# A change to a kernel

A Trainium2 kernel in raw Bass. Each change is traced through the code before it is run; then its result is given, and at the end why.

## The kernel

This version passes the check below. Parts that the changes do not touch are left out, as marked.

~~~python
from contextlib import ExitStack
import concourse.bass as bass
import numpy as np
from concourse import mybir
F32 = mybir.dt.float32
ALU = mybir.AluOpType
ACT = mybir.ActivationFunctionType
AX = mybir.AxisListType
P = 128
B = 2
N = 1024
D = 128
H = 16
DH = 64
NT = N // P
TT = B * NT
T = B * N
NP = H // 2
INNER = H * DH
BANK = 512
# ... lines 21 to 23 left out
class Core:
# ... lines 25 to 32 left out
    def signals(self, names):
        out = []
        for n in names.split():
            if n not in self.named:
                self.named[n] = self.ctx.enter_context(self.nc.semaphore(n))
            out.append(self.named[n])
        return out
    def clear_signals(self):
        nums = sorted(s.num for s in self.named.values())
# ... lines 42 to 47 left out
def modulation(core, name, ident, mod, gate_a, gate_b, bias_row):
    nc, ins = core.nc, core.ins
    cond_in, trans_ready, condT_ready, modulated, gates_done, act_step, dve_step = core.signals(
        "cond_in trans_ready condT_ready modulated gates_done act_step dve_step")
    core.clear_signals()
    with ExitStack() as c:
        sb = lambda n, s: core.sbuf(c, n, s)
        W = sb("mod_w", [P, 6 * D])
        cT = sb("mod_cT", [P, B])
        e = sb("mod_e", [P, B])
        cb = sb("mod_cb", [P, B, P])
        t1 = sb("mod_t1", [P, 2 * B * D])
        t2 = sb("mod_t2", [P, 2 * B * D])
        t3 = sb("mod_t3", [P, 2 * B * D])
# ... lines 62 to 65 left out
        def _(sp):
            sp.dma_start(W[:, :], ins[name + "_wmod"]).then_inc(cond_in, 16)
            with nc.allow_non_contiguous_dma(reason="256 values"):
# ... lines 69 to 75 left out
        def _(dve):
# ... lines 77 to 79 left out
            nc.vector.reciprocal(e[:, :], e[:, :]).then_inc(dve_step, 1)
# ... lines 81 to 83 left out
            nc.vector.tensor_copy(cb[:, :, :], cT[:, :].unsqueeze(2).to_broadcast([P, B, P])).then_inc(condT_ready, 1)
# ... lines 85 to 108 left out
            half = B * D
            nc.vector.tensor_copy(gate_a[:, :, :], t1[:, 0:half].rearrange("p (b d) -> p b d", b=B)).then_inc(dve_step, 1)
            nc.vector.tensor_copy(gate_b[:, :, :], t1[:, half:2 * half].rearrange("p (b d) -> p b d", b=B)).then_inc(dve_step, 1)
        @block.tensor
        def _(pe):
# ... lines 114 to 117 left out
            for g, k in enumerate((2, 5)):
                for b in range(B):
                    at = (g * B + b) * D
                    last = nc.tensor.matmul(ps_g[:, at:at + D], cb[:, b, :], W[:, D * k:D * k + D],
                                            start=(g == 0 and b == 0), stop=True, skip_group_check=True)
            last.then_inc(modulated, 1)
def layer_norm(core, X, xT, ident, expo, shift, scale, bias_row):
    nc = core.nc
    dve_step, powered, normed, xhatT, evac = core.signals("dve_step powered normed xhatT evac")
    core.clear_signals()
    with ExitStack() as c:
# ... lines 129 to 135 left out
        def _(dve):
# ... lines 137 to 140 left out
            nc.vector.tensor_tensor(xc[:, :, :], X[:, :, :], m[:, :].unsqueeze(2).to_broadcast([P, TT, D]),
# ... lines 142 to 149 left out
            nc.vector.tensor_tensor(xc[:, :, :], xc[:, :, :], v[:, :].unsqueeze(2).to_broadcast([P, TT, D]),
                                    op=ALU.mult).then_inc(normed, 1)
            if bias_row is not None:
                for b in range(B):
                    rows = X[:, b * NT:(b + 1) * NT, :]
                    nc.vector.tensor_tensor(rows, rows, bias_row[:, b, :].unsqueeze(1).to_broadcast([P, NT, D]),
# ... lines 156 to 162 left out
        def _(pool):
            pool.wait_ge(dve_step, 6)
            nc.gpsimd.tensor_tensor(v[:, :], v[:, :], expo[:, 0:1].to_broadcast([P, TT]), op=ALU.pow).then_inc(powered, 1)
        @block.tensor
        def _(pe):
            pe.wait_ge(normed, 1)
            for i in range(TT // 4):
                for j in range(4):
                    last = nc.tensor.transpose(ps[i][:, j * P:(j + 1) * P], xc[:, 4 * i + j, :], ident[:, :])
# ... lines 172 to 179 left out
def project_qkv(core, layer, b, xT, w_qkv, qT, kT, V, ident, expo, extra):
    nc = core.nc
    (x_copied, qk_made, v_made, v_out, squared, summed, powered, qk_ready, qkT_made, qkT_out,
     dve_step, pool_step) = core.signals(
        "x_copied qk_made v_made v_out squared summed powered qk_ready qkT_made qkT_out dve_step pool_step")
    core.clear_signals()
    with ExitStack() as c:
        sb = lambda n, s: core.sbuf(c, n, s)
        xs = sb("qkv_x", [P, P])
        sq = sb("qkv_sq", [P, 2 * INNER])
        qk = sb("qkv_qk", [P, 2 * INNER])
        rn = sb("qkv_rn", [P, 2 * H])
        U = core.psum(c, "qkv_u", 2 * INNER)
        Z = core.psum(c, "qkv_z", 2 * INNER)
        block = c.enter_context(nc.Block())
        heads = lambda t: t[:, :].rearrange("p (h d) -> p h d", d=DH)
        halves = lambda t: t[:, :].rearrange("p (h s d) -> p h s d", s=2, d=DH // 2)
        @block.gpsimd
        def _(pool):
            with pool.Fori(0, NT) as t:
                pool.wait_ge(v_made, t + 1)
                nc.gpsimd.tensor_copy(xs[:, :], xT[:, bass.ts(t + b * NT, P)]).then_inc(x_copied, 1)
                if layer == 0:
                    pool.wait_ge(summed, t + 1)
                    nc.gpsimd.tensor_tensor(rn[:, :], rn[:, :], expo[:, 0:1].to_broadcast([P, 2 * H]),
                                            op=ALU.pow).then_inc(pool_step, 1)
                    pool.wait_ge(pool_step, t + 1)
                    nc.gpsimd.tensor_tensor(rn[:, 0:H], rn[:, 0:H], extra[:, :], op=ALU.mult).then_inc(powered, 1)
        @block.tensor
        def _(pe):
            pe.sem_inc(v_made, 1)
            pe.sem_inc(qkT_made, 1)
            with pe.Fori(0, NT) as t:
                pe.wait_ge(x_copied, t + 1)
                pe.wait_ge(qk_ready, t + 1)
                for j in range(4):
                    last = nc.tensor.matmul(U[:, j * BANK:(j + 1) * BANK], xs[:, :], w_qkv[:, j * BANK:(j + 1) * BANK],
                                            start=True, stop=True)
                last.then_inc(qk_made, 1)
                pe.wait_ge(qkT_out, 4 * t + 4)
                for j in range(2):
                    last = nc.tensor.matmul(Z[:, j * BANK:(j + 1) * BANK], xs[:, :],
                                            w_qkv[:, (4 + j) * BANK:(5 + j) * BANK], start=True, stop=True)
                last.then_inc(v_made, 1)
                pe.wait_ge(v_out, 2 * t + 2)
                pe.wait_ge(qk_ready, t + 2)
                for j in range(2 * NP):
                    last = nc.tensor.transpose(Z[:, j * P:(j + 1) * P], qk[:, j * P:(j + 1) * P], ident[:, :])
                last.then_inc(qkT_made, 1)
        @block.scalar
        def _(act):
            act.sem_inc(qkT_out, 4)
            with act.Fori(0, NT) as t:
                if layer == 0:
                    act.wait_ge(qk_made, t + 1)
                    nc.scalar.activation(sq[:, :], U[:, :], ACT.Square).then_inc(squared, 1)
                act.wait_ge(v_made, t + 2)
                for j in range(2):
                    nc.scalar.activation(V[:, bass.ds(t, 1), j * (H // 2):(j + 1) * (H // 2), 0:DH],
                                         Z[:, j * BANK:(j + 1) * BANK].rearrange("p (a h d) -> p a h d", a=1, d=DH),
                                         ACT.Copy).then_inc(v_out, 1)
                act.wait_ge(qkT_made, t + 2)
                for j, dst in enumerate((qT, kT)):
                    for s in range(2):
                        nc.scalar.activation(dst[:, 4 * s:4 * s + 4, bass.ts(t, P)],
                                             Z[:, (2 * j + s) * BANK:(2 * j + s + 1) * BANK].rearrange("p (a q) -> p a q", q=P),
                                             ACT.Copy).then_inc(qkT_out, 1)
        @block.vector
        def _(dve):
            dve.sem_inc(qk_ready, 1)
            with dve.Fori(0, NT) as t:
                if layer == 0:
                    dve.wait_ge(squared, t + 1)
                    nc.vector.tensor_reduce(rn[:, :], heads(sq), axis=AX.X, op=ALU.add).then_inc(dve_step, 1)
                    dve.wait_ge(dve_step, t + 1)
                    nc.vector.tensor_scalar(rn[:, :], rn[:, :], 1e-24, None, op0=ALU.max).then_inc(summed, 1)
                    dve.wait_ge(powered, t + 1)
                    dve.wait_ge(qkT_made, t + 1)
                    nc.vector.tensor_tensor(heads(qk), heads(U), rn[:, :].unsqueeze(2).to_broadcast([P, 2 * H, DH]),
                                            op=ALU.mult).then_inc(qk_ready, 1)
                else:
                    cos, sin = extra
                    dve.wait_ge(qk_made, t + 1)
                    u, s, o = halves(U), halves(sq), halves(qk)
                    half = DH // 2
                    tab = lambda x: x[:, bass.ds(t, 1), :].to_broadcast([P, 2 * H, half])
                    nc.vector.tensor_tensor(s[:, :, 0, :], u[:, :, 1, :], tab(sin), op=ALU.mult).then_inc(dve_step, 1)
                    nc.vector.tensor_tensor(s[:, :, 1, :], u[:, :, 0, :], tab(sin), op=ALU.mult).then_inc(dve_step, 1)
                    dve.wait_ge(qkT_made, t + 1)
                    nc.vector.tensor_tensor(o[:, :, 0, :], u[:, :, 0, :], tab(cos), op=ALU.mult).then_inc(dve_step, 1)
                    nc.vector.tensor_tensor(o[:, :, 1, :], u[:, :, 1, :], tab(cos), op=ALU.mult).then_inc(dve_step, 1)
                    dve.wait_ge(dve_step, 6 * t + 4)
                    nc.vector.tensor_tensor(o[:, :, 0, :], o[:, :, 0, :], s[:, :, 0, :], op=ALU.subtract).then_inc(dve_step, 1)
                    nc.vector.tensor_tensor(o[:, :, 1, :], o[:, :, 1, :], s[:, :, 1, :], op=ALU.add).then_inc(dve_step, 1)
                    dve.wait_ge(dve_step, 6 * t + 6)
# ... lines 275 to 308 stand in the diff
                last.then_inc(scores_made, 1)
            def transpose(i, h):
                pe.wait_ge(probs_made, i * H + h + 1)
                for half, done, out in ((0, probsT_a, a_out), (1, probsT_b, b_out)):
                    pe.wait_ge(out, i * H + h + 1)
                    for j in range(4):
# ... lines 315 to 338 stand in the diff
                                            start=(j == 0), stop=(j == NP - 1))
# ... lines 340 to 358 stand in the diff
                        project(i - 1, i * H + h)
                        pe.wait_ge(x_step, i)
            pe.sem_inc(scores_made, 1)
# ... lines 362 to 372 stand in the diff
            def biggest(i, h):
# ... lines 374 to 398 stand in the diff
                dve.wait_ge(x_step, i + 1)
                row = X[:, bass.ds(i + b * NT, 1), :]
# ... lines 401 to 460 stand in the diff
        "loaded logits_made act_step dve_step pick_made counts_made w_made wT_made wT_out stored")
    core.clear_signals()
    with ExitStack() as c:
        sb = lambda n: core.sbuf(c, n, [P, TT, E0])
        small = lambda n: core.sbuf(c, n, [P, TT])
        Wr = core.sbuf(c, "wr", [P, E0])
        rev = core.sbuf(c, "rev", [P, E0])
        reset = core.sbuf(c, "reset", [P, 2 * E0 * TT])
        p, e, q = sb("r_p"), sb("r_e"), sb("r_q")
        m, s, r, top, top2 = small("r_m"), small("r_s"), small("r_r"), small("r_t1"), small("r_t2")
        OH = core.sbuf(c, "r_oh", [P, 2 * E0, TT])
        RK = core.sbuf(c, "r_rk", [P, 2 * E0, TT])
        TO = core.sbuf(c, "r_to", [P, 2 * E0, TT])
        w = sb("r_w")
        wT = core.sbuf(c, "r_wT", [E0, T])
        psl = core.psum(c, "r_l", TT * E0)
        psc = core.psum(c, "r_c", 2 * E0 * TT)
        pst = core.psum(c, "r_tot", 2 * E0 * TT)
        psw = core.psum(c, "r_wt", T)
        block = c.enter_context(nc.Block())
        wide = lambda t: t[:, :].unsqueeze(2).to_broadcast([P, TT, E0])
        revb = rev[:, :].unsqueeze(1).to_broadcast([P, TT, E0])
        pick = lambda k: OH[:, k * E0:(k + 1) * E0, :].rearrange("p e t -> p t e")
        flat = lambda t: t[:, :, :].rearrange("p g t -> p (g t)")
        @block.sync
        def _(sp):
            sp.dma_start(Wr[:, :], ins["L0_ffn_Wr"]).then_inc(loaded, 16)
            sp.dma_start(rev[:, :], ins["const_rev"].to_broadcast([P, E0])).then_inc(loaded, 16)
            sp.dma_start(reset[:, :], ins["const_reset"][:, 0:2 * E0 * TT].to_broadcast([P, 2 * E0 * TT])).then_inc(loaded, 16)
            sp.wait_ge(wT_out, 4)
            sp.dma_start(wts_dram[0:E0, :], wT[:, :]).then_inc(stored, 16)
            sp.wait_ge(stored, 16)
        @block.tensor
        def _(pe):
            pe.wait_ge(loaded, 48)
            for t in range(TT):
                last = nc.tensor.matmul(psl[:, t * E0:(t + 1) * E0], xT[:, t * P:(t + 1) * P], Wr[:, :],
                                        start=(t == 0), stop=True, skip_group_check=True)
            last.then_inc(logits_made, 1)
            pe.wait_ge(pick_made, 2)
            nc.tensor.matmul(psc[:, :], tri[:, :], flat(OH), start=True, stop=True)
            nc.tensor.matmul(pst[:, :], ones[:, :], flat(OH), start=True, stop=True).then_inc(counts_made, 1)
            pe.wait_ge(w_made, 1)
            for t in range(TT):
                last = nc.tensor.transpose(psw[0:E0, t * P:(t + 1) * P], w[:, t, :], ident[:, :])
                if t % 4 == 3:
                    last.then_inc(wT_made, 1)
        @block.scalar
        def _(act):
            act.wait_ge(dve_step, 2)
            nc.scalar.activation(e[:, :, :], e[:, :, :], ACT.Exp).then_inc(act_step, 1)
            for j in range(4):
                act.wait_ge(wT_made, j + 1)
                nc.scalar.activation(wT[:, j * BANK:(j + 1) * BANK], psw[0:E0, j * BANK:(j + 1) * BANK],
                                     ACT.Copy).then_inc(wT_out, 1)
        @block.vector
        def _(dve):
            done = 0
            dve.wait_ge(loaded, 48)
            def then(ins_):
                nonlocal done
                ins_.then_inc(dve_step, 1)
                done += 1
                dve.wait_ge(dve_step, done)
            dve.wait_ge(logits_made, 1)
            l = psl[:, :].rearrange("p (t e) -> p t e", e=E0)
            then(nc.vector.tensor_reduce(m[:, :], l, axis=AX.X, op=ALU.max))
            then(nc.vector.tensor_tensor(e[:, :, :], l, wide(m), op=ALU.subtract))
            dve.wait_ge(act_step, 1)
            then(nc.vector.tensor_reduce(s[:, :], e[:, :, :], axis=AX.X, op=ALU.add))
            then(nc.vector.reciprocal(r[:, :], s[:, :]))
            then(nc.vector.tensor_tensor(p[:, :, :], e[:, :, :], wide(r), op=ALU.mult))
            for k, best in enumerate((top, top2)):
# ... lines 534 to 538 left out
                nc.vector.sem_inc(pick_made, 1)
# ... lines 540 to 542 left out
            then(nc.vector.reciprocal(r[:, :], s[:, :]))
# ... lines 544 to 554 left out
            nc.vector.sem_inc(w_made, 1)
def experts_first(core, X, xT, wts_dram, ident, gate_fm):
    nc, ins = core.nc, core.ins
    FC, RING = F0 // P, 4
    (base_in, w_in0, w_in1, base_made, h_made, g_made, gw_made, down_made, y_out, yT_made, x_done) = core.signals(
        "base_in w_in0 w_in1 base_made h_made g_made gw_made down_made y_out yT_made x_done")
# ... lines 561 to 564 left out
    with ExitStack() as c:
# ... lines 566 to 577 left out
        def _(sp):
            sp.dma_start(b2[:, :], ins["L0_ffn_b2"]).then_inc(base_in, 16)
            sp.dma_start(wT[:, :], wts_dram[0:E0, :]).then_inc(base_in, 16)
            with sp.Fori(0, E0 // 2) as i:
                for s in range(2):
# ... lines 583 to 585 left out
                    with nc.allow_non_contiguous_dma(reason="512 values"):
                        sp.dma_start(b1[s][:, :], ins["L0_ffn_b1"][bass.ds(e, 1), :].rearrange("e (c p) -> p (e c)", p=P)).then_inc(w_in[s], 16)
                    sp.dma_start(W2[s][:, :, :], ins["L0_ffn_W2"][bass.ds(e, 1), :, :].rearrange("e (c p) d -> p (e c) d", p=P)).then_inc(w_in[s], 16)
                    sp.dma_start(WB[s][:, :], wts_dram[bass.ds(e, 1), :].to_broadcast([P, T])).then_inc(w_in[s], 16)
        @block.tensor
        def _(pe):
# ... lines 592 to 605 left out
            pe.sem_inc(down_made, 2 * U)
# ... lines 607 to 615 left out
            for j in range(NJ):
                pe.wait_ge(y_out, j + 1)
                for t in range(4):
                    at = j * BANK + t * P
                    last = nc.tensor.transpose(Hp[j][:, t * P:(t + 1) * P], yT[:, at:at + P], ident[:, :])
                last.then_inc(yT_made, 1)
        @block.scalar
        def _(act):
            act.sem_inc(g_made, RING)
# ... lines 625 to 634 left out
        def _(dve):
# ... lines 636 to 645 left out
            add_transposed(nc, dve, X, Y, yT, Hp, gate_fm, y_out, yT_made, x_done)
def add_transposed(nc, dve, X, Y, yT, back, gate_fm, y_out, yT_made, x_done):
    for j in range(T // BANK):
        b = j * BANK // N
        nc.vector.tensor_scalar(yT[:, j * BANK:(j + 1) * BANK], Y[j][:, :], gate_fm[:, b:b + 1], None,
                                op0=ALU.mult).then_inc(y_out, 1)
    for j in range(T // BANK):
        dve.wait_ge(yT_made, j + 1)
        rows = X[:, 4 * j:4 * j + 4, :]
        nc.vector.tensor_tensor(rows, rows, back[j][:, :].rearrange("p (t d) -> p t d", d=D), op=ALU.add).then_inc(x_done, 1)
def prepare_second(core, ident, guT, dnT, rwT, sgT, suT, sdT):
    nc, ins = core.nc, core.ins
    loaded, banked, out_made = core.signals("loaded banked out_made")
    core.clear_signals()
    NPAIR = E1 // 2
    with ExitStack() as c:
# ... lines 662 to 667 left out
        Z = [core.psum(c, "z", BANK) for _ in range(4)]
# ... lines 669 to 692 left out
        def _(pe):
            pe.wait_ge(loaded, 96)
            for n, (src, _) in enumerate(batches):
                if n >= 4:
                    pe.wait_ge(out_made, sum(copies[:n - 3]))
                for j, x in enumerate(src):
                    x = x.rearrange("p a i -> p (a i)") if len(x.shape) == 3 else x
                    rows = x.shape[0]
                    last = nc.tensor.transpose(Z[n % 4][:, j * P:j * P + rows], x, ident[0:rows, 0:rows])
                last.then_inc(banked, 1)
        @block.vector
        def _(dve):
            for n, (_, dst) in enumerate(batches):
                dve.wait_ge(banked, n + 1)
                for to, view in dst:
                    nc.vector.tensor_copy(to, view(Z[n % 4])).then_inc(out_made, 1)
def route_second(core, xT, wts_dram, ident, tri, ones, rwT):
    nc, ins = core.nc, core.ins
    (loaded, logits_made, act_step, dve_step, pick_made, counts_made, w_made, wT_made, wT_out, stored) = core.signals(
# ... lines 712 to 714 left out
    with ExitStack() as c:
        sb = lambda n: core.sbuf(c, n, [P, TT, E1])
# ... lines 717 to 720 left out
        score, v, gt, eq, rk = sb("score"), sb("v"), sb("gt"), sb("eq"), sb("rk")
# ... lines 722 to 724 left out
        w = sb("w")
# ... lines 726 to 731 left out
        wide = lambda t: t[:, :].unsqueeze(2).to_broadcast([P, TT, E1])
# ... lines 733 to 735 left out
        def _(sp):
            sp.dma_start(bias[:, :], ins["L1_ffn_e_score_correction_bias"].rearrange("(a e) -> a e", a=1).to_broadcast([P, E1])).then_inc(loaded, 16)
            sp.dma_start(reset_t[:, :], ins["const_reset"].to_broadcast([P, W])).then_inc(loaded, 16)
            sp.dma_start(reset_e[:, :], ins["const_reset_e"].to_broadcast([P, W])).then_inc(loaded, 16)
# ... lines 740 to 743 left out
        def _(pe):
# ... lines 745 to 752 left out
            for t in range(TT):
                last = nc.tensor.transpose(psw[0:E1, t * P:(t + 1) * P], w[:, t, :], ident[:, :])
# ... lines 755 to 757 left out
        def _(act):
            act.wait_ge(logits_made, 1)
            nc.scalar.activation(flat(score), psl[:, :], ACT.Sigmoid).then_inc(act_step, 1)
            for j in range(4):
                act.wait_ge(wT_made, j + 1)
                nc.scalar.activation(wT[:, j * BANK:(j + 1) * BANK], psw[0:E1, j * BANK:(j + 1) * BANK],
                                     ACT.Copy).then_inc(wT_out, 1)
        @block.vector
        def _(dve):
# ... lines 767 to 774 left out
            then(nc.vector.tensor_tensor(v[:, :, :], score[:, :, :], bias[:, :].unsqueeze(1).to_broadcast([P, TT, E1]), op=ALU.add))
# ... lines 776 to 779 left out
            eighth = top[:, :, TOP1 - 1:TOP1].to_broadcast([P, TT, E1])
# ... lines 781 to 788 left out
            nc.vector.sem_inc(pick_made, 1)
# ... lines 790 to 792 left out
            then(nc.vector.reciprocal(r[:, :], s[:, :]))
# ... lines 794 to 801 left out
            nc.vector.sem_inc(w_made, 1)
def experts_second(core, X, xT, wts_dram, ident, gate_fm, guT, dnT, sgT, suT, sdT):
    nc = core.nc
    (wb_in0, wb_in1, g_made, u_made, g_cut, u_cut, u_scaled, silu_made, prod_made, down_made, y_out, yT_made, x_done) = core.signals(
        "wb_in0 wb_in1 g_made u_made g_cut u_cut u_scaled silu_made prod_made down_made y_out yT_made x_done")
# ... lines 807 to 809 left out
    with ExitStack() as c:
# ... lines 811 to 819 left out
        def _(sp):
            for m in range(NPAIR):
                if m >= 2:
                    sp.wait_ge(u_scaled, (m - 1) * NJ)
                for e in range(2):
                    sp.dma_start(WB[m % 2][e * I1:(e + 1) * I1, :],
                                 wts_dram[2 * m + e:2 * m + e + 1, :].to_broadcast([I1, T])).then_inc(wb_in[m % 2], 16)
        @block.tensor
        def _(pe):
# ... lines 829 to 848 left out
            for j in range(NJ):
                pe.wait_ge(y_out, j + 1)
                for t in range(4):
                    at = j * BANK + t * P
                    last = nc.tensor.transpose((Gp + Up)[j][:, t * P:(t + 1) * P], yT[:, at:at + P], ident[:, :])
                last.then_inc(yT_made, 1)
        @block.vector
        def _(dve):
# ... lines 857 to 883 left out
            add_transposed(nc, dve, X, Y, yT, Gp + Up, gate_fm, y_out, yT_made, x_done)
# ... lines 885 to 893 left out
ORIGIN = N - P + P // 2 + NG
TABLE = ORIGIN + P
HID = 2 * H
def kerple_tables(core, kron1, kron2, hid_tab, score_tab, V):
    nc, ins = core.nc, core.ins
    zeroed, loaded, act_step, dve_step, tab_made, multiplied, done = core.signals(
        "zeroed loaded act_step dve_step tab_made multiplied done")
    core.clear_signals()
    with ExitStack() as c:
# ... lines 903 to 914 left out
        def _(dve):
            for t in zero:
                nc.vector.memset(t[:, :], 0.0).then_inc(zeroed, 1)
            nc.vector.memset(V[:, :, :, DH:DH + 1], 1.0).then_inc(zeroed, 1)
# ... lines 919 to 960 left out
        def _(pe):
            pe.wait_ge(tab_made, 1)
            for at in range(0, TABLE, BANK):
                w = min(BANK, TABLE - at)
                last = nc.tensor.matmul(ps[:, at:at + w], w1k[0:64, :], dist[0:64, at:at + w], start=True, stop=True)
            last.then_inc(multiplied, 1)
def refined_attention(core, b, X, arena, kT, V, w_out, ident, gate, q_dram, kron1, kron2, hid_tab, score_tab):
# ... lines 968 to 970 left out
    f_in = core.signals(names)
    (q_saved, q_in, s_made, s_out_act, s_out_dve, h_made, hid_made, gelu_made, r_made, kerple_added, f_made, max_made,
     p_made, z_made, z_out_act, z_out_dve, pv_made, o_inv, o_normed, oT_made, oT_out, y_made, x_step, x_done, o_step) = core.signals(
        "q_saved q_in s_made s_out_act s_out_dve h_made hid_made gelu_made r_made kerple_added f_made max_made "
        "p_made z_made z_out_act z_out_dve pv_made o_inv o_normed oT_made oT_out y_made x_step x_done o_step")
    core.clear_signals()
    DV = DH + 1
# ... lines 978 to 980 left out
    units = [(i, g, at, min(BANK, (i + 1) * P - at)) for i in range(NT) for g in range(NG) for at in range(0, (i + 1) * P, BANK)]
    first_unit = [next(n for n, u in enumerate(units) if u[0] == i) for i in range(NT)] + [len(units)]
    first_z = [i * (i + 1) // 2 for i in range(NT + 1)]
    with ExitStack() as c:
        qs = core.sbuf(c, "qs", [P, NP, P])
        work = core.sbuf(c, "work", [P, SLOTS, N])
# ... lines 987 to 996 left out
        on = work[:, 4, :]
        oT = work[:, 0, :]
# ... lines 999 to 1002 left out
        O = lambda k: bank(4 + k)
        y = bank(7)
        @block.sync
        def _(sp):
            sp.dma_start(q_dram[:, :], arena[:, 0:NP * N]).then_inc(q_saved, 16)
            sp.wait_ge(q_saved, 16)
            for i in range(NT):
# ... lines 1010 to 1012 left out
                sp.dma_start(qs[:, :, :], q_dram.rearrange("p (a n) -> p a n", a=NP)[:, :, i * P:(i + 1) * P]).then_inc(q_in, 16)
# ... lines 1014 to 1026 left out
        def _(pe):
            def hidden(n):
                i, g, at, w = units[n]
                if n >= 2:
                    pe.wait_ge(hid_made, 2 * (n - 1))
                for a in range(QA):
                    last = nc.tensor.matmul(hp(n, a)[:, 0:w], kron1[a][:, :], F[:, g, at:at + w], start=True, stop=True)
                last.then_inc(h_made, 1)
            def refine(n):
                i, g, at, w = units[n]
# ... lines 1037 to 1043 left out
            def transpose(m, i, jb):
                for k in range(4):
                    if jb == 0:
                        pe.wait_ge(p_made, NG * i + 4 * k + 4)
                    if m and k % 2:
                        pe.wait_ge(z_out_act, 2 * (m - 1) + k // 2 + 1)
                    elif m:
                        pe.wait_ge(z_out_dve, 2 * (m - 1) + k // 2 + 1)
                    for g in range(4 * k, 4 * k + 4):
                        last = nc.tensor.transpose(bank(k)[:, (g % 4) * P:(g % 4 + 1) * P], F[:, g, jb * P:(jb + 1) * P], ident[:, :])
                    last.then_inc(z_made, 1)
            def values(m, i, jb):
                pe.wait_ge(z_out_dve, 2 * m + 2)
                pe.wait_ge(z_out_act, 2 * m + 2)
                for k, (lo, cnt) in enumerate(OBANKS):
                    for h in range(lo, lo + cnt):
                        last = nc.tensor.matmul(O(k)[:, (h - lo) * DV:(h - lo + 1) * DV], pT(m)[:, h * P:(h + 1) * P], V[:, jb, h, :],
                                                start=(jb == 0 and h == lo), stop=(jb == i), skip_group_check=True)
                last.then_inc(pv_made, 1)
            for i in range(NT):
                L = (i + 1) * P
                pe.wait_ge(q_in, 16 * (i + 1))
                for h in range(H):
# ... lines 1067 to 1072 left out
                    r = slice(DH * (h % 2), DH * (h % 2) + DH)
                    for at in range(0, L, BANK):
                        w = min(BANK, L - at)
                        last = nc.tensor.matmul(bank(2 * (h % 2) + at // BANK)[:, 0:w], qs[r, h // 2, :],
                                                kT[r, h // 2, at:at + w], start=True, stop=True)
# ... lines 1078 to 1088 left out
                for m in range(lo, hi + 1):
                    if m < hi:
                        transpose(m, i, m - lo)
                    if m > lo:
                        values(m - 1, i, m - 1 - lo)
                pe.wait_ge(o_normed, i + 1)
                for j in range(NP):
                    last = nc.tensor.transpose(bank(j // 4)[:, (j % 4) * P:(j % 4 + 1) * P], on[:, j * P:(j + 1) * P], ident[:, :])
                last.then_inc(oT_made, 1)
                pe.wait_ge(oT_out, 2 * i + 2)
                for j in range(NP):
                    last = nc.tensor.matmul(y[:, 0:D], oT[:, j * P:(j + 1) * P], w_out[:, j, :], start=(j == 0), stop=(j == NP - 1))
                last.then_inc(y_made, 1)
        @block.scalar
        def _(act):
            for i in range(NT):
                L = (i + 1) * P
                for h in range(0, H, 2):
# ... lines 1107 to 1109 left out
                    nc.scalar.activation(work[:, n % SLOTS, 0:L], PS[:, 0:L], ACT.Copy, scale=DH ** -0.5).then_inc(s_out_act, 1)
# ... lines 1111 to 1115 left out
                act.wait_ge(max_made, i + 1)
                for g in range(NG):
                    nc.scalar.activation(F[:, g, 0:L], F[:, g, 0:L], ACT.Exp, bias=nmax[:, g:g + 1]).then_inc(p_made, 1)
                for m in range(first_z[i], first_z[i + 1]):
                    for k in (1, 3):
                        act.wait_ge(z_made, 4 * m + k + 1)
                        if m - 2 >= 0:
                            act.wait_ge(pv_made, m - 1)
                        nc.scalar.activation(z_to(m, k), z_in(k), ACT.Copy).then_inc(z_out_act, 1)
                act.wait_ge(oT_made, i + 1)
                nc.scalar.activation(oT[:, BANK:2 * BANK], bank(1), ACT.Copy).then_inc(oT_out, 1)
        @block.gpsimd
        def _(pool):
            for n, (i, g, at, w) in enumerate(units):
                pool.wait_ge(h_made, n + 1)
                start = ORIGIN - (i * P + g) + at
                nc.gpsimd.tensor_tensor(F[:, g, at:at + w], F[:, g, at:at + w], score_tab[:, start:start + w],
                                        op=ALU.add).then_inc(kerple_added, 1)
        @block.vector
        def _(dve):
            def hidden(n):
                i, g, at, w = units[n]
# ... lines 1138 to 1140 left out
                for a in range(QA):
                    start = ORIGIN - (i * P + g + 64 * a) + at
                    nc.vector.tensor_tensor(hs(n)[:, a * BANK:a * BANK + w], hp(n, a)[:, 0:w], hid_tab[:, start:start + w],
                                            op=ALU.add).then_inc(hid_made, 1)
            def refined(n):
                i, g, at, w = units[n]
                dve.wait_ge(r_made, n + 1)
                dve.wait_ge(kerple_added, n + 1)
                row = F[:, g, at:at + w]
                nc.vector.tensor_tensor_reduce(out=row, in0=rp(n)[:, 0:w], in1=row, scale=1.0, scalar=2 * NEG,
                                               op0=ALU.add, op1=ALU.max,
                                               accum_out=mx[:, at // BANK, g:g + 1]).then_inc(f_made, 1)
            for i in range(NT):
                L = (i + 1) * P
                for h in range(1, H, 2):
# ... lines 1156 to 1158 left out
                    nc.vector.tensor_scalar(work[:, n % SLOTS, 0:L], PS[:, 2 * BANK:2 * BANK + L], DH ** -0.5, None,
# ... lines 1160 to 1167 left out
                if L <= BANK:
                    nc.vector.tensor_scalar(nmax[:, :], mx[:, 0, :], -1.0, None, op0=ALU.mult).then_inc(max_made, 1)
                else:
                    nc.vector.tensor_tensor(mx[:, 0, :], mx[:, 0, :], mx[:, 1, :], op=ALU.max).then_inc(o_step, 1)
                    dve.wait_ge(o_step, i + 1 - NT // 2)
                    nc.vector.tensor_scalar(nmax[:, :], mx[:, 0, :], -1.0, None, op0=ALU.mult).then_inc(max_made, 1)
                for m in range(first_z[i], first_z[i + 1]):
                    for k in (0, 2):
                        dve.wait_ge(z_made, 4 * m + k + 1)
                        if m - 2 >= 0:
                            dve.wait_ge(pv_made, m - 1)
                        nc.vector.tensor_copy(z_to(m, k), z_in(k)).then_inc(z_out_dve, 1)
                dve.wait_ge(pv_made, first_z[i + 1])
                for k, (lo, cnt) in enumerate(OBANKS):
                    o = O(k)[:, 0:cnt * DV].rearrange("p (h d) -> p h d", d=DV)
                    nc.vector.reciprocal(osum[:, lo:lo + cnt], o[:, :, DH]).then_inc(o_inv, 1)
                dve.wait_ge(o_inv, len(OBANKS) * (i + 1))
                for k, (lo, cnt) in enumerate(OBANKS):
                    o = O(k)[:, 0:cnt * DV].rearrange("p (h d) -> p h d", d=DV)
                    last = nc.vector.tensor_tensor(on[:, lo * DH:(lo + cnt) * DH].rearrange("p (h d) -> p h d", d=DH), o[:, :, 0:DH],
                                                   osum[:, lo:lo + cnt].unsqueeze(2).to_broadcast([P, cnt, DH]), op=ALU.mult)
                last.then_inc(o_normed, 1)
                dve.wait_ge(oT_made, i + 1)
                nc.vector.tensor_copy(oT[:, 0:BANK], bank(0)).then_inc(oT_out, 1)
                dve.wait_ge(y_made, i + 1)
                nc.vector.tensor_tensor(yg[:, :], y[:, 0:D], gate[:, b, :], op=ALU.mult).then_inc(x_step, 1)
                dve.wait_ge(x_step, i + 1)
                row = X[:, i + b * NT, :]
                nc.vector.tensor_tensor(row, row, yg[:, :], op=ALU.add).then_inc(x_done, 1)
def host_constants():
# ... lines 1198 to 1202 left out
    freq = (np.float32(1.0) / np.float32(10000.0) ** (np.arange(0, DH, 2, dtype=np.float32) / np.float32(DH))).astype(np.float32)
    angle = np.outer(np.arange(N, dtype=np.float32), freq).astype(np.float32)
    tiles = lambda t: np.ascontiguousarray(t.reshape(NT, P, DH // 2).transpose(1, 0, 2).astype(np.float32))
# ... lines 1206 to 1216 left out
def program(nc, ins, out, stages="01234"):
    with ExitStack() as ctx:
        core = Core(nc, ctx, ins)
        sb = lambda n, s: core.sbuf(ctx, n, s)
        X = sb("X", [P, TT, D])
        xT = sb("xT", [P, T])
        ident = sb("ident", [P, P])
        expo = sb("expo", [P, 1])
        mod = sb("mod", [P, 6, B])
        gate_a = sb("gate_a", [P, B, D])
        gate_b = sb("gate_b", [P, B, D])
        rows = sb("rows", [P, B, D])
        tri, ones = sb("tri", [P, P]), sb("ones", [P, P])
        q_dram = nc.dram_tensor("queries", (P, NP * N), F32, kind="Internal").ap()
        wts_dram = nc.dram_tensor("expert_weights", (E1, T), F32, kind="Internal").ap()
        loaded, const_made = core.signals("loaded const_made")
        core.clear_signals()
        with nc.Block() as block:
            @block.sync
            def _(sp):
                sp.dma_start(X[:, :, :], ins["L0_attn_x"].rearrange("b (t p) d -> p (b t) d", p=P)).then_inc(loaded, 16)
                sp.dma_start(ident[:, :], ins["const_ident"]).then_inc(loaded, 16)
# ... lines 1239 to 1245 left out
        if "0" in stages:
            modulation(core, "L0", ident, mod, gate_a, gate_b, None)
            bias, staged = core.signals("bias staged")
            core.clear_signals()
            with nc.Block() as block:
                @block.sync
                def _(sp):
                    sp.dma_start(rows[:, 0, :], ins["L0_attn_b_out"].rearrange("(a d) -> a d", a=1).to_broadcast([P, D])).then_inc(bias, 16)
# ... lines 1254 to 1260 left out
            layer_norm(core, X, xT, ident, expo, mod[:, 0, :], mod[:, 1, :], rows)
            with ExitStack() as c:
                sc = lambda n, s: core.sbuf(c, n, s)
                w_qkv = sc("w_qkv", [P, 3 * INNER])
                w_out = sc("w_out", [P, NP, D])
                hscale = sc("hscale", [P, H])
                qT, kT, V = sc("qT", [P, NP, N]), sc("kT", [P, NP, N]), sc("V", [P, NT, H, DH])
                scaled, = core.signals("scaled")
                core.clear_signals()
                with nc.Block() as block:
                    @block.sync
                    def _(sp):
                        sp.dma_start(w_qkv[:, :], ins["L0_attn_w_qkv"]).then_inc(loaded, 16)
                        sp.dma_start(w_out[:, :, :], ins["L0_attn_w_out"].rearrange("(j p) d -> p j d", p=P)).then_inc(loaded, 16)
                        sp.dma_start(hscale[:, :], ins["L0_attn_logit_scale"].rearrange("h a c -> (a c) h").to_broadcast([P, H])).then_inc(loaded, 16)
# ... lines 1276 to 1284 left out
                for b in range(B):
                    project_qkv(core, 0, b, xT, w_qkv, qT, kT, V, ident, expo, hscale)
                    cosine_attention(core, b, X, qT, kT, V, w_out, ident, gate_a)
        if "1" in stages:
            if "0" not in stages:
                modulation(core, "L0", ident, mod, gate_a, gate_b, None)
            layer_norm(core, X, xT, ident, expo, mod[:, 3, :], mod[:, 4, :], None)
            route_first(core, xT, wts_dram, ident, tri, ones)
            experts_first(core, X, xT, wts_dram, ident, mod[:, 5, :])
        if "2" in stages:
            modulation(core, "L1", ident, mod, gate_a, gate_b, None)
            layer_norm(core, X, xT, ident, expo, mod[:, 0, :], mod[:, 1, :], None)
            with ExitStack() as c:
                arena = core.sbuf(c, "arena", [P, NG * N])
                kT = core.sbuf(c, "kT", [P, NP, N])
                V = core.sbuf(c, "V", [P, NT, H, DH + 1])
                w_out = core.sbuf(c, "w_out", [P, NP, D])
# ... lines 1302 to 1305 left out
                qT = arena[:, 0:NP * N].rearrange("p (a n) -> p a n", a=NP)
                w_qkv = arena[:, NP * N:NP * N + 3 * INNER]
                kerple_tables(core, kron1, kron2, hid_tab, score_tab, V)
                for b in range(B):
                    with ExitStack() as c2:
                        cos = core.sbuf(c2, "cos", [P, NT, DH // 2])
                        sin = core.sbuf(c2, "sin", [P, NT, DH // 2])
# ... lines 1313 to 1321 left out
                        project_qkv(core, 1, b, xT, w_qkv, qT, kT, V, ident, expo, (cos, sin))
                    refined_attention(core, b, X, arena, kT, V, w_out, ident, gate_a, q_dram, kron1, kron2, hid_tab, score_tab)
        if "3" in stages:
            if "2" not in stages:
                modulation(core, "L1", ident, mod, gate_a, gate_b, None)
            layer_norm(core, X, xT, ident, expo, mod[:, 3, :], mod[:, 4, :], None)
            with ExitStack() as c:
# ... lines 1329 to 1333 left out
                prepare_second(core, ident, guT, dnT, rwT, sgT, suT, sdT)
                route_second(core, xT, wts_dram, ident, tri, ones, rwT)
                experts_second(core, X, xT, wts_dram, ident, mod[:, 5, :], guT, dnT, sgT, suT, sdT)
        stored, = core.signals("stored")
# ... lines 1338 to 1343 left out
def kernel(**inputs):
# ... lines 1345 to 1350 left out
    out = nc.dram_tensor("out", (B, N, D), F32, kind="ExternalOutput").ap()
    program(nc, ins, out)
    return run_bass_kernel_spmd(nc, [arrays], core_ids=[0]).results[0]["out"]
~~~

## The check

Each version is built for the chip and then run in the instruction-level simulator with its race detector on. The run must end, and the outputs must be finite and agree with the reference within bounds. A version can fail by a data race, a semaphore race, a deadlock, NaN or inf, wrong values, a read of memory that it has not written, or a refusal by the build. The simulator fills memory that was never written with NaN and refuses most reads of bytes that still belong to an earlier tile. The race detector takes semaphore waits and drains, with what follows from them, as order. Queue order serves between TensorE's matmuls and transposes, except in the row-tile case below; on another engine it does not order a compute instruction's write after an earlier compute instruction's read, whatever the distance. It also counts as data races, when nothing orders them, two engines on one PSUM bank and 32-partition quadrant, reads included; two matmuls from different row tiles of one tiling mode into one bank and quadrant; and two Pool instructions in which different Q7 cores both read or both write the same 16 partitions, the cores being counted from each operand's start partition. A wait on an engine's compute instruction covers its earlier compute instructions. Most reads of SBUF or PSUM bytes last written under another tensor's name are refused, padding included.

## Change 1, to the kernel above

~~~diff
--- before.py
+++ after.py
@@ -275,34 +275,32 @@
                     nc.vector.sem_inc(qk_ready, 1)
 def cosine_attention(core, b, X, qT, kT, V, w_out, ident, gate):
     nc = core.nc
-    (q_copied, scores_made, max_made, probs_made, probsT_a, probsT_b, a_out, b_out, pv_made, sums_inv, o_normed,
-     oT_made, oT_out, y_made, x_step, x_done) = core.signals(
-        "q_copied scores_made max_made probs_made probsT_a probsT_b a_out b_out pv_made sums_inv o_normed oT_made oT_out "
-        "y_made x_step x_done")
+    (q_copied, scores_made, max_made, exp_made, sum_inv, probs_made, probsT_a, probsT_b, a_out, b_out, pv_made,
+     oT_out, y_made, x_step, x_done) = core.signals(
+        "q_copied scores_made max_made exp_made sum_inv probs_made probsT_a probsT_b a_out b_out pv_made "
+        "oT_out y_made x_step x_done")
     core.clear_signals()
     with ExitStack() as c:
         sb = lambda n, s: core.sbuf(c, n, s)
         pb = lambda n, w: core.psum(c, n, w)
         qs = sb("ca_q", [P, NP, P])
         probs = [sb(f"ca_p{i}", [P, N]) for i in range(2)]
-        probsT = [sb(f"ca_pT{i}", [P, N]) for i in range(2)]
+        probsT = [sb(f"ca_pT{i}", [P, N]) for i in range(4)]
         nmax = sb("ca_nmax", [P, H])
         sums = sb("ca_sum", [P, H])
-        rsum = sb("ca_rsum", [P, H])
-        on = sb("ca_on", [P, INNER])
         oT = sb("ca_oT", [P, INNER])
         yg = sb("ca_yg", [P, D])
         S = [pb(f"ca_s{i}", N) for i in range(2)]
         Z = [pb(f"ca_z{i}", BANK) for i in range(2)]
-        O = pb("ca_o", INNER)
+        O = [pb(f"ca_o{i}", BANK) for i in range(2)]
         block = c.enter_context(nc.Block())
-        OT_AT, Y_AT = 3, 5
+        Y_AT = 4
         @block.tensor
         def _(pe):
             def scores(i, h):
                 r = slice(DH * (h % 2), DH * (h % 2) + DH)
                 if h >= 2:
-                    pe.wait_ge(probs_made, i * H + h - 1)
+                    pe.wait_ge(exp_made, i * H + h - 1)
                 for j in range(2):
                     last = nc.tensor.matmul(S[h % 2][:, j * BANK:(j + 1) * BANK], qs[r, h // 2, :],
                                             kT[r, h // 2, j * BANK:(j + 1) * BANK], start=True, stop=True)
@@ -315,24 +313,20 @@
                         at = (4 * half + j) * P
                         last = nc.tensor.transpose(Z[half][:, j * P:(j + 1) * P], probs[h % 2][:, at:at + P], ident[:, :])
                     last.then_inc(done, 1)
-            def values(i, h):
-                pe.wait_ge(a_out, i * H + h + 2)
-                pe.wait_ge(b_out, i * H + h + 2)
-                if h == 0:
-                    pe.wait_ge(o_normed, i + 1)
+            def values(i, pair):
+                h = 2 * pair
+                pe.wait_ge(a_out, i * H + h + 3)
+                pe.wait_ge(b_out, i * H + h + 3)
+                if pair % 4 == 0:
+                    pe.wait_ge(oT_out, 2 * i + pair // 4 + 1)
                 for j in range(NT):
-                    last = nc.tensor.matmul(O[:, h * DH:(h + 1) * DH], probsT[h % 2][:, j * P:(j + 1) * P],
-                                            V[:, j, h, 0:DH], start=(j == 0), stop=(j == NT - 1))
+                    for s in range(2):
+                        last = nc.tensor.matmul(O[pair // 4][DH * s:DH * s + DH, (pair % 4) * P:(pair % 4 + 1) * P],
+                                                V[:, j, h + s, 0:DH], probsT[(h + s) % 4][:, j * P:(j + 1) * P],
+                                                start=(j == 0), stop=(j == NT - 1))
                 last.then_inc(pv_made, 1)
-            def transpose_out(i, heads_before):
-                pe.wait_ge(o_normed, i + 2)
-                for half, out in ((0, a_out), (1, b_out)):
-                    pe.wait_ge(out, heads_before + 1)
-                    for j in range(4):
-                        at = (4 * half + j) * P
-                        last = nc.tensor.transpose(Z[half][:, j * P:(j + 1) * P], on[:, at:at + P], ident[:, :])
-                last.then_inc(oT_made, 1)
             def project(i, heads_before):
+                pe.wait_ge(oT_out, 2 * i + 4)
                 pe.wait_ge(a_out, heads_before + 1)
                 for j in range(NP):
                     last = nc.tensor.matmul(Z[0][:, 0:D], oT[:, j * P:(j + 1) * P], w_out[:, j, :],
@@ -340,19 +334,15 @@
                 last.then_inc(y_made, 1)
             def tile(i, follows):
                 for h in range(H):
-                    if follows and h < 2:
-                        values(i - 1, H - 2 + h)
-                        if h == 0:
-                            transpose(i - 1, H - 1)
+                    if follows and h == 0:
+                        transpose(i - 1, H - 1)
                     if h == 0:
                         pe.wait_ge(q_copied, i + 1)
                     scores(i, h)
-                    if follows and h == OT_AT:
-                        transpose_out(i - 1, i * H + h - 1)
-                    if h >= 2:
-                        values(i, h - 2)
-                    if follows and h == OT_AT:
-                        pe.wait_ge(oT_out, 2 * i)
+                    if follows and h == 1:
+                        values(i - 1, NP - 1)
+                    if h >= 3 and h % 2:
+                        values(i, (h - 3) // 2)
                     if h >= 1:
                         transpose(i, h - 1)
                     if follows and h == Y_AT:
@@ -362,11 +352,8 @@
             tile(0, False)
             with pe.Fori(1, NT) as i:
                 tile(i, True)
-            values(NT - 1, H - 2)
             transpose(NT - 1, H - 1)
-            values(NT - 1, H - 1)
-            transpose_out(NT - 1, NT * H)
-            pe.wait_ge(oT_out, 2 * NT)
+            values(NT - 1, NP - 1)
             project(NT - 1, NT * H)
         @block.vector
         def _(dve):
@@ -374,25 +361,25 @@
                 dve.wait_ge(scores_made, i * H + h + 2)
                 nc.vector.tensor_reduce(nmax[:, h:h + 1], S[h % 2][:, :], axis=AX.X, op=ALU.max,
                                         negate=True).then_inc(max_made, 1)
-            def evacuate(i, h):
+            def normalize(i, h):
+                dve.wait_ge(exp_made, i * H + h + 1)
+                nc.vector.reciprocal(sums[:, h:h + 1], sums[:, h:h + 1]).then_inc(sum_inv, 1)
+                dve.wait_ge(sum_inv, i * H + h + 1)
+                nc.vector.tensor_scalar(probs[h % 2][:, :], probs[h % 2][:, :], sums[:, h:h + 1], None,
+                                        op0=ALU.mult).then_inc(probs_made, 1)
+            def evacuate(i, h, follows):
                 dve.wait_ge(probsT_a, i * H + h + 1)
-                if h >= 2:
-                    dve.wait_ge(pv_made, i * H + h - 1)
-                nc.vector.tensor_copy(probsT[h % 2][:, 0:BANK], Z[0][:, :]).then_inc(a_out, 1)
+                if h >= 4 or follows:
+                    dve.wait_ge(pv_made, i * NP + h // 2 - 1)
+                nc.vector.tensor_copy(probsT[h % 4][:, 0:BANK], Z[0][:, :]).then_inc(a_out, 1)
             def copy_queries(i):
                 dve.wait_ge(scores_made, i * H + 1)
                 nc.vector.tensor_copy(qs[:, :, :], qT[:, :, bass.ts(i, P)]).then_inc(q_copied, 1)
-            def normalize(i):
-                dve.wait_ge(probs_made, i * H + H)
-                nc.vector.reciprocal(rsum[:, :], sums[:, :]).then_inc(sums_inv, 1)
-                dve.wait_ge(sums_inv, i + 1)
-                dve.wait_ge(pv_made, i * H + H)
-                nc.vector.tensor_tensor(on[:, :].rearrange("p (h d) -> p h d", d=DH),
-                                        O[:, :].rearrange("p (h d) -> p h d", d=DH),
-                                        rsum[:, :].unsqueeze(2).to_broadcast([P, H, DH]), op=ALU.mult).then_inc(o_normed, 1)
-            def evacuate_out(i):
-                dve.wait_ge(oT_made, i + 1)
-                nc.vector.tensor_copy(oT[:, 0:BANK], Z[0][:, :]).then_inc(oT_out, 1)
+            def evacuate_out(i, k, follows):
+                dve.wait_ge(pv_made, i * NP + 4 * k + 4)
+                if follows:
+                    dve.wait_ge(y_made, i)
+                nc.vector.tensor_copy(oT[:, k * BANK:(k + 1) * BANK], O[k][:, :]).then_inc(oT_out, 1)
             def add_to_x(i):
                 dve.wait_ge(y_made, i + 1)
                 nc.vector.tensor_tensor(yg[:, :], Z[0][:, 0:D], gate[:, b, :], op=ALU.mult).then_inc(x_step, 1)
@@ -401,60 +388,59 @@
                 nc.vector.tensor_tensor(row, row, yg[:, :].unsqueeze(1), op=ALU.add).then_inc(x_done, 1)
             def tile(i, follows):
                 for h in range(H):
+                    if h >= 1:
+                        normalize(i, h - 1)
+                    elif follows:
+                        normalize(i - 1, H - 1)
                     if h == 0:
                         copy_queries(i)
-                        if follows:
-                            evacuate(i - 1, H - 1)
                     biggest(i, h)
-                    if follows and h == 1:
-                        normalize(i - 1)
-                    if follows and h == OT_AT:
-                        evacuate_out(i - 1)
                     if h >= 1:
-                        evacuate(i, h - 1)
+                        evacuate(i, h - 1, follows)
+                    elif follows:
+                        evacuate(i - 1, H - 1, True)
+                    if follows and h == 2:
+                        evacuate_out(i - 1, 1, True)
                     if follows and h == Y_AT:
                         add_to_x(i - 1)
+                    if h == 10:
+                        evacuate_out(i, 0, follows)
             dve.sem_inc(a_out, 1)
-            dve.sem_inc(o_normed, 1)
+            dve.sem_inc(oT_out, 2)
             tile(0, False)
             with dve.Fori(1, NT) as i:
                 tile(i, True)
-            evacuate(NT - 1, H - 1)
-            normalize(NT - 1)
-            evacuate_out(NT - 1)
+            normalize(NT - 1, H - 1)
+            evacuate(NT - 1, H - 1, True)
+            evacuate_out(NT - 1, 1, True)
             add_to_x(NT - 1)
         @block.scalar
         def _(act):
-            def exponentiate(i, h):
+            def exponentiate(i, h, follows):
                 act.wait_ge(max_made, i * H + h + 1)
                 if h >= 2:
                     act.wait_ge(probsT_b, i * H + h - 1)
                 nc.scalar.activation(probs[h % 2][:, :], S[h % 2][:, :], ACT.Exp, bias=nmax[:, h:h + 1],
-                                     accum_out=sums[:, h:h + 1]).then_inc(probs_made, 1)
-            def evacuate(i, h):
+                                     accum_out=sums[:, h:h + 1]).then_inc(exp_made, 1)
+            def evacuate(i, h, follows):
                 act.wait_ge(probsT_b, i * H + h + 1)
-                if h >= 2:
-                    act.wait_ge(pv_made, i * H + h - 1)
-                nc.scalar.activation(probsT[h % 2][:, BANK:N], Z[1][:, :], ACT.Copy).then_inc(b_out, 1)
-            def evacuate_out(i):
-                act.wait_ge(oT_made, i + 1)
-                nc.scalar.activation(oT[:, BANK:INNER], Z[1][:, :], ACT.Copy).then_inc(oT_out, 1)
+                if h >= 4 or follows:
+                    act.wait_ge(pv_made, i * NP + h // 2 - 1)
+                nc.scalar.activation(probsT[h % 4][:, BANK:N], Z[1][:, :], ACT.Copy).then_inc(b_out, 1)
             def tile(i, follows):
                 for h in range(H):
-                    if h == 0 and follows:
-                        evacuate(i - 1, H - 1)
-                        act.wait_ge(sums_inv, i)
-                    exponentiate(i, h)
-                    if follows and h == OT_AT:
-                        evacuate_out(i - 1)
+                    if h < 2 and follows:
+                        act.wait_ge(probsT_b, i * H + h - 1)
+                    exponentiate(i, h, follows)
                     if h >= 1:
-                        evacuate(i, h - 1)
+                        evacuate(i, h - 1, follows)
+                    elif follows:
+                        evacuate(i - 1, H - 1, True)
             act.sem_inc(b_out, 1)
             tile(0, False)
             with act.Fori(1, NT) as i:
                 tile(i, True)
-            evacuate(NT - 1, H - 1)
-            evacuate_out(NT - 1)
+            evacuate(NT - 1, H - 1, True)
 def route_first(core, xT, wts_dram, ident, tri, ones):
     nc, ins = core.nc, core.ins
     (loaded, logits_made, act_step, dve_step, pick_made, counts_made, w_made, wT_made, wT_out, stored) = core.signals(
~~~

### Trace

1. Hunks in order.
 - Signals: `exp_made` and `sum_inv` enter; `sums_inv`, `o_normed` and `oT_made` leave. There are 15 names on each side.
 - Buffers: `probsT` goes from 2 to 4; `rsum` and `on` go; `O` becomes two one-bank tensors; `Y_AT` goes from 5 to 4.
 - PE: `scores` waits on `exp_made`. `values` takes a head pair and writes O transposed into partition halves. `transpose_out` is gone, and `project` waits on `oT_out`. Tile order and tail change.
 - DVE: per-head `normalize` on `probs`; `evacuate` uses slots h % 4; `evacuate_out` copies `O[k]` to `oT`; order, seeds and tail change.
 - ACT: `exponentiate` increments `exp_made`; `evacuate` uses slots h % 4; there is a new `probsT_b` wait for h < 2; `evacuate_out` is gone.

2. Space. PSUM: S takes 2 x 2 banks, Z 2 and O 2, so 8 banks as before. SBUF gains 8192 bytes and loses 4096 + 64. The large visible tensors here (`w_qkv` 12288, `w_out` 4096, `qT`, `kT` and `V` 32768 each, about 22 KiB of outer tensors, about 33 KiB in this block) stay near 170 KiB, far from 208 KiB.

3. Layout of the new product. `probsT[..][:, j*P:(j+1)*P]` holds keys by queries. With `V[:, j, h + s, 0:DH]` stationary, the output is 64 feature rows by 128 queries. Head 2*pair + s lands at partitions 64s..64s+63, columns (pair % 4)*128 of bank pair // 4. The old `oT` chunk j held features 128j..128j+127, that is heads 2j and 2j+1. `oT[:, k * BANK:(k + 1) * BANK]` from `O[k]` gives chunk pair at pair*128, so `project` sees the same layout. All 128 x 512 words of each O bank are written before the copy.

4. Do the interleaved groups s=0 and s=1 clear each other? For j=0 both have `start=True` in the same bank. The Trainium skill's PSUM page says first_mm clears the bank only on the 32-partition quadrants written, and that groups in different quadrants are independent. s=0 covers quadrants 0-1 and s=1 covers 2-3. The next pair's start clears bits, not data, and the previous pair is finished by then. Both matmuls use K=128, so no different row tiles meet. The TensorE page takes the column tile from the output's start partition, and 64 is allowed. How a group check treats two open groups in one bank is not printed; by the quadrant rule nothing overlaps.

5. Scale. `normalize` waits `exp_made` 16i+h+1, takes the reciprocal of one `sums` column in place, waits `sum_inv` 16i+h+1, then multiplies `probs[h % 2]` and increments `probs_made`. Each count is one per head. `transpose` waits `probs_made` 16i+h+1, so it reads normalized rows. The old divide by the sum is now done on the probabilities, which is the same mathematics.

6. Can ACT overwrite `sums` or `probs` too early? For `sums[:, h]`, exp(i,h) waits `max_made` 16i+h+1, from a `biggest` after normalize(i-1,h) on DVE, and a wait covers earlier instructions. For `probs`, exp(i,h) with h >= 2 waits `probsT_b` 16i+h-1, which is transpose(i,h-2). For h=0 in tile 1 the wait is 15, transpose(0,14), and for h=1 it is 16, transpose(0,15). Those are the right slot predecessors, and `probsT_a` precedes on PE.

7. S reuse. scores(i,h) waits `exp_made` 16i+h-1, exp(i,h-2), which itself followed `biggest`. For h=0 and 1 in a later tile, transpose(i-1,15) comes first on PE and waits `probs_made` 16i, behind exp(i-1,15). Closed. `nmax` columns are rewritten after normalize(i-1,15) waited `exp_made` 16i, so ACT has read them.

8. The four `probsT` slots. Head 4 of tile 0 waits `pv_made` 1: pair 0, heads 0 and 1. Head 5 waits the same count. Head 15 of tile i waits 8i+6: pair 5, heads 10 and 11, and slot 3 last held head 11. Head 0 of tile 1 waits 7: pair 6, head 12 in slot 0. Head 2 of tile 1 waits 8: pair 7. Tile 0 heads 0-3 write fresh slots. `values` waits `a_out` and `b_out` 16i+2*pair+3, which is the seed 1 plus evacuations through head 2*pair+1. The last is 112+14+3 = 129 = 1+128.

9. O and `oT`. `oT_out` is seeded with 2. evacuate_out(0,0) at h=10 makes 3, (0,1) in tile 1 at h=2 makes 4, (1,0) makes 5. values(1,0) needs 3 and values(1,4) needs 4, the previous copies out of their banks. values(0,0) and (0,4) need 1 and 2, met by the seed. All increments come from DVE, so no other engine's increment can meet these waits.
 evacuate_out(i,0) waits `pv_made` 8i+4, pairs 0-3, while PE may be writing `O[1]`, another bank. `oT` is overwritten only after `y_made` i. evacuate_out(i-1,1) in tile i waits `y_made` i-1, zero in tile 1, where nothing has yet read `oT`. project(i-1) waits `oT_out` 2i+2, both halves. The last wait is 18 = 2+16.

10. Does anything wait in a circle?
 - Tile 1 start: DVE normalize(0,15) needs exp(0,15), already fed by biggest(0,15). PE transpose(0,15) needs `probs_made` 16, `a_out` 16 and `b_out` 16, from evacuations of head 14 at h=15.
 - DVE `copy_queries` needs `scores_made` 17, issued earlier. scores(1,0) then feeds biggest(1,0), then evacuate(0,15) with `pv_made` 6.
 - ACT does exp(1,0), then evacuate(0,15). PE at h=1 issues scores(1,1), then values(0,7) on `a_out` 17 and `b_out` 17.
 - Middle, h=9: PE scores 9, values pair 3 (heads 6, 7, evacuated at h=8 at the latest), transpose 8. DVE did normalize 8 and biggest 9 before evacuate 8. At h=10, evacuate_out(i,0) needs pair 3, already issued.
 - Tail: transpose, values(7,7), project on PE; normalize, evacuate, evacuate_out, add on DVE; evacuate on ACT. Each finds its producer ahead.

11. Z[0] around `project`. At h=4 PE issues transpose(i,3), then project waits `a_out` 16i+5, evacuation through head 3. DVE at h=4 evacuates head 3 and then runs `add_to_x`. PE waits `x_step` i before reusing Z[0]. `yg` is rewritten a tile later, after many DVE self-waits on `sum_inv` that cover the earlier read. Closed.

12. Operands of the new instructions. The `tensor_scalar` has equal input and output ranges and a [P, 1] fp32 pointer, all at partition 0. The O copy reads PSUM on DVE into SBUF. Matmul outputs are 128 columns inside one bank. All are legal.

13. Weighing: no step left a fault. The riskiest new access is the interleaved half-bank accumulation in O, closed by `O[pair // 4][DH * s:DH * s + DH, ...]` keeping groups in separate quadrants, with bank reuse closed by `pe.wait_ge(oT_out, 2 * i + pair // 4 + 1)`. The remaining doubt is the unseen group check. The forecast is a pass.

Verdict before the run: it passes the check (chance of passing: 88 in 100).

### Result

The version passed the check.

## Why change 1 passed

A near version deadlocked:

~~~text
DeadlockException: Deadlock detected!
simulate(): machine quiescent with 24 timeline(s) still parked — deadlock:
  core 0 I-1533: parked on SemWait { wait: SyncWait { sync_type: semaphore, id: 127, ant_name: Some("scores_made"), wait_mode: sem_ge_reg, wait_value: None, wait_reg: Some("DVE_tmp_1530") }, receive_overhead_ns: 7 }
  core 0 I-1862: parked on SemWait { wait: SyncWait { sync_type: semaphore, id: 128, ant_name: Some("max_made"), wait_mode: sem_ge_reg, wait_value: None, wait_reg: Some("Activation_tmp_1859") }, receive_overhead_ns: 8 }
[cut]
~~~

From that version to this one:

~~~diff
--- before.py
+++ after.py
@@ -389,20 +389,20 @@
             def tile(i, follows):
                 for h in range(H):
+                    if h >= 1:
+                        normalize(i, h - 1)
+                    elif follows:
+                        normalize(i - 1, H - 1)
                     if h == 0:
                         copy_queries(i)
-                        if follows:
-                            normalize(i - 1, H - 1)
                     biggest(i, h)
                     if h >= 1:
-                        normalize(i, h - 1)
-                    if h >= 2:
-                        evacuate(i, h - 2, follows)
+                        evacuate(i, h - 1, follows)
                     elif follows:
-                        evacuate(i - 1, H - 2 + h, True)
+                        evacuate(i - 1, H - 1, True)
                     if follows and h == 2:
                         evacuate_out(i - 1, 1, True)
                     if follows and h == Y_AT:
                         add_to_x(i - 1)
-                    if h == 11:
+                    if h == 10:
                         evacuate_out(i, 0, follows)
             dve.sem_inc(a_out, 1)
@@ -412,5 +412,4 @@
                 tile(i, True)
             normalize(NT - 1, H - 1)
-            evacuate(NT - 1, H - 2, True)
             evacuate(NT - 1, H - 1, True)
             evacuate_out(NT - 1, 1, True)
~~~

The easiest place to break is the tile boundary. On PE, `transpose(i - 1, H - 1)` comes before `scores(i, 0)`, and it waits `a_out` 16i: the seed 1 plus every evacuation through head 14. If head 14 is evacuated behind `biggest(i, 0)`, which waits for `scores(i, 0)`, the wait closes a circle. The line that keeps it open is `evacuate(i, h - 1, follows)`: head 14 is copied out at h = 15 of the old tile.

The near version had `evacuate(i - 1, H - 2 + h, True)`, which at h = 0 copies head 14 after `biggest(i, 0)`. In tile 1, `scores_made` stands at 17 (seed 1 plus 16) while `biggest` needs 18. PE would wait `a_out` 16 and find 15. The message fits: a wait on `scores_made` from DVE, and one on `max_made` from Activation, which `exponentiate(1, 0)` needs at 17. The message does not name the PE wait or the trip, so the trip is likely.

By the code a second circle would follow at h = 4 (not run): `project` needs `a_out` 16i+5, head 3, while that version evacuates only head 2 there before `add_to_x`.

The deciding rule comes from the code: each engine follows its program order, and a semaphore wait ends only when its count is reached.

The trace in hindsight. Step 10 decided it: it puts the "evacuations of head 14 at h=15", the point where the near version differs. Step 11 closes the other exposed place, `project` at 16i+5 with head 3 evacuated first. The "15 names" of step 1 hold for the tuple and the string of the new call. Step 2 uses sizes partly left out. The doubt left in step 4, how two open groups in one bank are treated, is settled for build and simulator; for the chip it rests on the skill's quadrant rule.

To carry over. When evacuations of a software-pipelined attention loop move by one head, walk the first trip after the loop boundary: check that the copy the old tile's last transpose waits for does not stand behind a wait on the new tile's first scores.
